# A change to a kernel

A Trainium2 kernel in Tile for eight cores. Each change is traced through the code before it is run; then its result is given, and at the end why.

## The inputs

From the reference program:

~~~python
kernel_name = 'mk_prb_d1_jaxref_r2_07ff84'
_drawn_inputs = setup_float32
def setup_float32(seed: int=0):
    np.random.seed(seed)
    _w = jnp.asarray
    def _L0_attn_setup():
        import jax, jax.numpy as jnp
        import numpy as np
        N_HEAD = 16
        Q_DIM = 64
        V_DIM = 64
        WINDOW = 129
        DIL = 1
        key = jax.random.key(0)
        ks = jax.random.split(key, 9)
        B, N, E = (1, 1024, 512)
        s = 0.02
        return {'x': jax.random.normal(ks[0], (B, N, E), jnp.float32), 'Wq': jax.random.normal(ks[1], (E, N_HEAD * Q_DIM), jnp.float32) * s, 'bq': jax.random.normal(ks[2], (N_HEAD * Q_DIM,), jnp.float32) * s, 'Wk': jax.random.normal(ks[3], (E, N_HEAD * Q_DIM), jnp.float32) * s, 'bk': jax.random.normal(ks[4], (N_HEAD * Q_DIM,), jnp.float32) * s, 'Wv': jax.random.normal(ks[5], (E, N_HEAD * V_DIM), jnp.float32) * s, 'bv': jax.random.normal(ks[6], (N_HEAD * V_DIM,), jnp.float32) * s, 'Wo': jax.random.normal(ks[7], (N_HEAD * V_DIM, E), jnp.float32) * s, 'bo': jax.random.normal(ks[8], (E,), jnp.float32) * s}
    _L0_attn_in = _L0_attn_setup()
    def _L0_ffn_setup():
        import jax, jax.numpy as jnp
        import numpy as np
        D_MODEL = 512
        M = 64
        INNER = 16
        key = jax.random.key(0)
        ks = jax.random.split(key, 9)
        def init(k, shape, fan_in):
            bound = 1.0 / np.sqrt(fan_in)
            return jax.random.uniform(k, shape, jnp.float32, -bound, bound)
        x = jax.random.normal(ks[0], (16, 2048, D_MODEL), dtype=jnp.float32)
        Win = init(ks[1], (D_MODEL, M), D_MODEL)
        bin_ = init(ks[2], (M,), D_MODEL)
        W1 = init(ks[3], (M, INNER), 1)
        b1 = init(ks[4], (M, INNER), 1)
        W2 = init(ks[5], (M, INNER), INNER)
        b2 = init(ks[6], (M,), INNER)
        Wout = init(ks[7], (M, D_MODEL), M)
        bout = init(ks[8], (D_MODEL,), M)
        return {'x': x, 'Win': Win, 'bin_': bin_, 'W1': W1, 'b1': b1, 'W2': W2, 'b2': b2, 'Wout': Wout, 'bout': bout}
    _L0_ffn_in = _L0_ffn_setup()
    _d = {'L0_attn_x': _L0_attn_in['x'], 'L0_attn_Wq': _L0_attn_in['Wq'], 'L0_attn_bq': _L0_attn_in['bq'], 'L0_attn_Wk': _L0_attn_in['Wk'], 'L0_attn_bk': _L0_attn_in['bk'], 'L0_attn_Wv': _L0_attn_in['Wv'], 'L0_attn_bv': _L0_attn_in['bv'], 'L0_attn_Wo': _L0_attn_in['Wo'], 'L0_attn_bo': _L0_attn_in['bo'], 'L0_ffn_Win': _L0_ffn_in['Win'], 'L0_ffn_bin_': _L0_ffn_in['bin_'], 'L0_ffn_W1': _L0_ffn_in['W1'], 'L0_ffn_b1': _L0_ffn_in['b1'], 'L0_ffn_W2': _L0_ffn_in['W2'], 'L0_ffn_b2': _L0_ffn_in['b2'], 'L0_ffn_Wout': _L0_ffn_in['Wout'], 'L0_ffn_bout': _L0_ffn_in['bout']}
    _x0 = _d['L0_attn_x']
    _d['L0_attn_x'] = jax.random.normal(jax.random.fold_in(jax.random.key(0), 1), (8, 1024, 512), dtype=_x0.dtype)
    del _x0
    return _d
def setup_float32(seed=0):
    import zlib
    import numpy as np
    out = dict(_drawn_inputs(seed))
    spreads = {}
    factors = {'L0_attn_bq': 25.596,
     'L0_attn_bk': 41.617,
     'L0_attn_bv': 4.228,
     'L0_attn_bo': 3.025,
     'L0_ffn_bin_': 8.0}
    for name, (base, spread) in spreads.items():
        noise = np.random.default_rng([zlib.crc32(name.encode()), seed]).standard_normal(out[name].shape)
        drawn = base * np.exp(spread * noise) if base else spread * noise
        out[name] = jnp.asarray(drawn.astype(out[name].dtype))
    for name, factor in factors.items():
        out[name] = (out[name] * factor).astype(out[name].dtype)
    return out
def setup_inputs():
    return {k: jnp.asarray(v).astype(jnp.bfloat16) for k, v in setup_float32(0).items()}
~~~

## The kernel

This version passes the check below.

~~~python
import concourse.bass as bass
import concourse.tile as tile
from concourse import mybir
from concourse.libnrt import PhysicalAddress, get_dma_mask_from_physical, logical_to_physical_core_id
from concourse.masks import make_identity
BF = mybir.dt.bfloat16
F32 = mybir.dt.float32
AF = mybir.ActivationFunctionType
ALU = mybir.AluOpType
AX = mybir.AxisListType
ENG = mybir.EngineType
def input_shard_spec():
    return {"L0_attn_x": (("core_a", "core_b", "hbm"), None, None)}
def root_of(arm):
    rank = arm.logical % 8
    return rank, logical_to_physical_core_id(arm.logical - rank, arm.node_id_4)
def kernel(tc, ins, outs):
    nc = tc.nc
    out = outs[0]
    g = {k.replace("L0_attn_", "").replace("L0_ffn_", ""): v for k, v in ins.items()}
    N, E = 1024, 512
    groups = [list(range(8))]
    nc.scalar.preload_act_table_set("natural_log_exp_and_others")
    with (
        tc.sbuf_pool(name="const", bufs=1) as cp,
        tc.sbuf_pool(name="work", bufs=2) as wp,
        tc.psum_pool(name="ps", bufs=2) as pp,
        tc.psum_pool(name="psacc", bufs=1) as pa,
    ):
        x_sb = cp.tile([128, 8, E], BF, name="x_sb")
        wv = cp.tile([128, 4, 1024], BF, name="wv")
        wq = cp.tile([128, 4, 1024], BF, name="wq")
        wk = cp.tile([128, 4, 1024], BF, name="wk")
        wo = cp.tile([128, 8, E], BF, name="wo")
        win = cp.tile([128, 4, 64], BF, name="win")
        woa = cp.tile([128, E], BF, name="woa")
        wob = cp.tile([128, E], BF, name="wob")
        brow = cp.tile([32, 128], BF, name="brow")
        bcol = cp.tile([128, 32], F32, name="bcol")
        w12 = cp.tile([128, 3, 16], BF, name="w12")
        fcol = cp.tile([128, 2], BF, name="fcol")
        ident = cp.tile([128, 128], BF, name="ident")
        ones = cp.tile([128, 64], BF, name="ones")
        halves = cp.tile([128, 2], BF, name="halves")
        eps = cp.tile([128, 1], F32, name="eps")
        c768 = cp.tile([128, 1], F32, name="c768")
        xnT = cp.tile([128, 4, 64 + N], BF, name="xnT")
        V = cp.tile([128, 9, 1024], BF, name="V")
        qT = cp.tile([128, 8, N], BF, name="qT")
        kT = cp.tile([128, 8, 64 + N + 64], BF, name="kT")
        make_identity(nc, ident[:])
        nc.vector.memset(eps[:], 1e-5)
        nc.vector.memset(c768[:], 768.0)
        nc.vector.memset(ones[:], 1.0)
        nc.vector.memset(halves[:], 0.0)
        nc.vector.memset(halves[0:64, 0:1], 1.0)
        nc.vector.memset(halves[64:128, 1:2], 1.0)
        xv = g["x"][0].rearrange("(t p) e -> p t e", p=128)
        wr = {n: g[n][:, :].rearrange("(k p) f -> p k f", p=128) for n in ("Wv", "Wk", "Wq", "Wo", "Win")}
        dma, gdma = nc.sync.dma_start, nc.gpsimd.dma_start
        dma(out=x_sb[:, 0:1, :], in_=xv[:, 0:1, :])
        dma(out=x_sb[:, 1:2, :], in_=xv[:, 1:2, :])
        dma(out=wv[:, :, 0:512], in_=wr["Wv"][:, :, 0:512])
        dma(out=x_sb[:, 2:4, :], in_=xv[:, 2:4, :])
        dma(out=x_sb[:, 4:8, :], in_=xv[:, 4:8, :])
        dma(out=win[:], in_=wr["Win"])
        dma(out=wv[:, :, 512:], in_=wr["Wv"][:, :, 512:])
        dma(out=wk[:], in_=wr["Wk"])
        dma(out=wq[:], in_=wr["Wq"])
        for h in range(2):
            sl = slice(64 * h, 64 * h + 64)
            for j, n in enumerate(("W1", "b1", "W2")):
                gdma(out=w12[sl, j, :], in_=g[n][:, :])
            for j, n in enumerate(("bin_", "b2")):
                gdma(out=fcol[sl, j : j + 1], in_=g[n][:].unsqueeze(1))
        for j, n in enumerate(("bq", "bk", "bv")):
            gdma(out=brow[8 * j : 8 * j + 8, :], in_=g[n][:].rearrange("(a b) -> a b", b=128))
        for j, n in enumerate(("bo", "bout")):
            gdma(out=brow[24 + 4 * j : 28 + 4 * j, :], in_=g[n][:].rearrange("(a b) -> a b", b=128))
        dma(out=wo[:], in_=wr["Wo"])
        dma(out=woa[0:64, :], in_=g["Wout"][:, :])
        dma(out=wob[64:128, :], in_=g["Wout"][:, :])
        nc.gpsimd.memset(V[0:64, 0, :], 0.0)
        nc.gpsimd.memset(V[64:128, 8, :], 0.0)
        nc.gpsimd.memset(kT[:, :, 0:64], 0.0)
        nc.gpsimd.memset(kT[:, :, 64 + N :], 0.0)
        nc.gpsimd.memset(woa[64:128, :], 0.0)
        nc.gpsimd.memset(wob[0:64, :], 0.0)
        bvT = cp.tile([128, 8], BF, name="bvT")
        bocol = cp.tile([128, 4], F32, name="bocol")
        ccol = cp.tile([128, 4], BF, name="ccol")
        crow = cp.tile([4, 128], BF, name="crow")
        C = cp.tile([128, 8, 8], F32, name="C")
        s_sb = cp.tile([128, 512], BF, name="s_sb")
        gacc = cp.tile([128, 512], F32, name="gacc")
        gT = cp.tile([128, 512], BF, name="gT")
        w12f = cp.tile([128, 3, 16], F32, name="w12f")
        gcon = cp.tile([128, 3], F32, name="gcon")
        gcb = cp.tile([128, 16], F32, name="gcb")
        cb = cp.tile([128, E], BF, name="cb")
        esum = cp.tile([128, 32], F32, name="esum")
        recv = cp.tile([128, 8, 7, E], BF, name="recv")
        xns = {}
        def stats(t):
            st = wp.tile([128, 6], F32, name="st")
            mv = wp.tile([128, 2], F32, name="mv")
            rs = wp.tile([128, 1], F32, name="rs")
            nc.vector.bn_stats(st[:], x_sb[:, t, :])
            nc.vector.bn_aggr(mv[:], st[:])
            nc.scalar.activation(rs[:], mv[:, 1:2], AF.Ln, bias=eps[:])
            nc.scalar.activation(rs[:], rs[:], AF.Exp, scale=-0.5)
            xns[t] = mv, rs
        segp = pa.tile([128, 4, 16], F32, name="segp", tag="num")
        def norm_tile(t):
            mv, rs = xns.pop(t)
            xn = wp.tile([128, E], BF, name="xn")
            nc.vector.tensor_scalar(xn[:], x_sb[:, t, :], mv[:, 0:1], rs[:], ALU.subtract, ALU.mult)
            pt = pp.tile([128, 4, 128], BF, name="pt", tag="mm")
            for k in range(4):
                nc.tensor.transpose(pt[:, k, :], xn[:, k * 128 : (k + 1) * 128], ident[:])
            for k in range(4):
                nc.tensor.matmul(
                    segp[:, k, 2 * t : 2 * t + 2], xn[:, k * 128 : (k + 1) * 128], halves[:], start=True, stop=True
                )
            nc.scalar.copy(xnT[:, :, 64 + t * 128 : 192 + t * 128], pt[:])
            if t == 7:
                nc.scalar.copy(xnT[:, :, 0:64], pt[:, :, 64:128])
        def bias_cols():
            pb = pp.tile([128, 32], BF, name="pb", tag="mm")
            nc.tensor.transpose(pb[:], brow[:], ident[0:32, 0:32])
            nc.vector.tensor_copy(bcol[:], pb[:])
            nc.vector.tensor_copy(bvT[:], pb[:, 16:24])
            nc.vector.tensor_tensor(bocol[:], bcol[:, 24:28], bcol[:, 28:32], ALU.add)
        def v_half(t, c, copy):
            p = pp.tile([128, 512], F32, name="pv", tag="mm")
            for k in range(4):
                nc.tensor.matmul(
                    p[:], xnT[:, k, t * 128 : t * 128 + 128], wv[:, k, c * 512 : c * 512 + 512],
                    start=k == 0, stop=k == 3,
                )
            sl = slice(c * 512, c * 512 + 512)
            if t == 0:
                copy(V[0:64, 8, sl], p[0:64, :])
                copy(V[64:128, 0, sl], p[64:128, :])
            else:
                copy(V[:, t, sl], p[:])
        def outside_sums():
            seg = cp.tile([128, 4, 18], F32, name="seg")
            nc.vector.memset(seg[:], 0.0)
            nc.vector.tensor_copy(seg[:, :, 1:17], segp[:])
            tot = cp.tile([128, 4], F32, name="tot")
            nc.vector.tensor_reduce(tot[:], seg[:], AX.X, ALU.add)
            pair = cp.tile([128, 4, 9], F32, name="pairs")
            sp2 = seg[:].rearrange("p k (a b) -> p k a b", b=2)
            nc.vector.tensor_tensor(pair[:], sp2[:, :, :, 0], sp2[:, :, :, 1], ALU.add)
            win8 = cp.tile([128, 4, 8], F32, name="win8")
            nc.vector.tensor_tensor(win8[:], pair[:, :, 0:8], pair[:, :, 1:9], ALU.add)
            xo = cp.tile([128, 4, 8], BF, name="xo")
            nc.vector.tensor_tensor(xo[:], tot[:].unsqueeze(2).broadcast_to((128, 4, 8)), win8[:], ALU.subtract)
            return xo
        def outside_v(xo):
            pc = pp.tile([128, 8, 8], F32, name="pc", tag="mm")
            for u in range(8):
                for k in range(4):
                    nc.tensor.matmul(
                        pc[:, u, :], wv[:, k, u * 128 : u * 128 + 128], xo[:, k, :], start=k == 0, stop=k == 3
                    )
            nc.vector.tensor_copy(C[:], pc[:])
        def qk_tile(w, b0, dst, off, u, lo, n, act=False):
            p = pp.tile([128, 512], F32, name="pqk", tag="mm")
            for k in range(4):
                nc.tensor.matmul(
                    p[:, :n], w[:, k, u * 128 : u * 128 + 128], xnT[:, k, 64 + lo : 64 + lo + n],
                    start=k == 0, stop=k == 3,
                )
            d, b = dst[:, u, off + lo : off + lo + n], bcol[:, b0 + u : b0 + u + 1]
            if act:
                nc.scalar.activation(d, p[:, :n], AF.Identity, bias=b)
            else:
                nc.vector.tensor_scalar(d, p[:, :n], b, None, ALU.add)
        def k_tile(u, lo, n, act=False):
            qk_tile(wk, 8, kT, 64, u, lo, n, act)
        def q_tile(u, lo, n, act=False):
            qk_tile(wq, 0, qT, 0, u, lo, n, act)
        def ffn_in():
            ps = pp.tile([128, 512], F32, name="ps", tag="mm")
            for k in range(4):
                for h in range(2):
                    nc.tensor.matmul(
                        ps[64 * h : 64 * h + 64, :], win[:, k, :], xnT[:, k, 64 + 512 * h : 576 + 512 * h],
                        start=k == 0, stop=k == 3, skip_group_check=True,
                    )
            nc.vector.tensor_copy(w12f[:], w12[:])
            nc.vector.tensor_scalar(w12f[:, 1, :], w12f[:, 1, :], -1.0, None, ALU.mult)
            nc.vector.tensor_copy(gcon[:, 0:2], fcol[:])
            nc.vector.tensor_tensor(gcb[:], w12[:, 1, :], w12[:, 2, :], ALU.mult)
            nc.vector.tensor_reduce(gcon[:, 2:3], gcb[:], AX.X, ALU.add)
            nc.vector.tensor_tensor(gcon[:, 2:3], gcon[:, 2:3], gcon[:, 1:2], ALU.add)
            nc.scalar.activation(s_sb[:], ps[:], AF.Identity, bias=gcon[:, 0:1])
        def ffn_hidden(h):
            uu = wp.tile([128, 512], BF, name="uu")
            nc.vector.tensor_scalar(
                uu[:], s_sb[:], w12f[:, 0, h : h + 1], w12f[:, 1, h : h + 1], ALU.mult, ALU.max
            )
            if h == 0:
                nc.vector.tensor_scalar(gacc[:], uu[:], w12f[:, 2, 0:1], gcon[:, 2:3], ALU.mult, ALU.add)
            else:
                nc.vector.scalar_tensor_tensor(
                    (gT if h == 15 else gacc)[:], uu[:], w12f[:, 2, h : h + 1], gacc[:], ALU.mult, ALU.add
                )
        def consts():
            pk = pp.tile([128, 4], F32, name="pk", tag="mm")
            for k in range(4):
                for u in range(8):
                    nc.tensor.matmul(
                        pk[:, k : k + 1], wo[:, u, k * 128 : k * 128 + 128], bvT[:, u : u + 1],
                        start=u == 0, stop=u == 7,
                    )
            nc.vector.tensor_tensor(ccol[:], pk[:], bocol[:], ALU.add)
        def consts_row():
            pr = pp.tile([4, 128], BF, name="pr", tag="mm")
            nc.tensor.transpose(pr[:], ccol[:], ident[:])
            nc.vector.tensor_copy(crow[:], pr[:])
        def consts_all():
            p = pp.tile([128, E], F32, name="pcb", tag="mm")
            for k in range(4):
                nc.tensor.matmul(
                    p[:, k * 128 : k * 128 + 128], ident[0:4, k : k + 1].broadcast_to((4, 128)), crow[:],
                    start=True, stop=True,
                )
            nc.vector.tensor_copy(cb[:], p[:])
        def bias_x(t):
            nc.gpsimd.tensor_tensor(x_sb[:, t, :], x_sb[:, t, :], cb[:], ALU.add)
        est = {}
        def scores(un):
            i, h = divmod(un, 2)
            sp = pa.tile([128, 2, 2, 512], F32, name="sp")
            for vv in range(2):
                for v in range(2):
                    u = 4 * h + 2 * vv + v
                    for s in range(2):
                        for r in range(2):
                            nc.tensor.matmul(
                                sp[:, r, vv, (2 * v + s) * 128 : (2 * v + s) * 128 + 128],
                                kT[64 * r : 64 * r + 64, u, (i + s) * 128 : (i + s) * 128 + 128],
                                qT[64 * r : 64 * r + 64, u, i * 128 : i * 128 + 128],
                                start=True, stop=True,
                            )
            e = wp.tile([128, 2, 4, 2, 128], BF, name="e", bufs=4)
            for vv in range(2):
                nc.scalar.activation(
                    e[:, :, 2 * vv : 2 * vv + 2, :, :].rearrange("p r v s q -> p r (v s q)"), sp[:, :, vv, :],
                    AF.Exp, accum_out=esum[:, 2 * un + vv : 2 * un + vv + 1],
                )
            for r in range(2):
                for s in range(2):
                    sg = 1 - 2 * s
                    nc.gpsimd.affine_select(
                        e[:, r, :, s, :], e[:, r, :, s, :], pattern=[[0, 4], [-sg, 128]],
                        compare_op=ALU.is_ge, fill=1.0, base=0, channel_multiplier=sg,
                    )
            est[un] = e
        def both_pieces(un):
            ez = wp.tile([128, 2, 4, 128], BF, name="ez")
            e = est[un]
            nc.vector.tensor_tensor(ez[:], e[:, :, :, 0, :], e[:, :, :, 1, :], ALU.add)
            est[un] = e, ez
        aT = {}
        nums = {}
        def attend(un):
            i, h = divmod(un, 2)
            e, ez = est.pop(un)
            num = pa.tile([128, 4, 128], F32, name="num")
            zp = pa.tile([128, 4, 128], F32, name="zp")
            for r in range(2):
                nc.tensor.matmul(
                    zp[64 * r : 64 * r + 64, :, :], ones[:], ez[:, r, :, :], start=True, stop=True,
                    skip_group_check=True,
                )
            for j in range(4):
                for s in range(2):
                    for r in range(2):
                        c0 = (2 * (4 * h + j) + r) * 64
                        nc.tensor.matmul(
                            num[64 * r : 64 * r + 64, j, :], V[:, i + s, c0 : c0 + 64], e[:, r, j, s, :],
                            start=s == 0, stop=s == 1, skip_group_check=True,
                        )
            L = wp.tile([128, 512], F32, name="L")
            R = wp.tile([128, 4, 128], F32, name="R")
            nc.scalar.activation(L[:], zp[:].rearrange("p a b -> p (a b)"), AF.Ln, bias=c768[:])
            nc.scalar.activation(R[:].rearrange("p a b -> p (a b)"), L[:], AF.Exp, scale=-1.0)
            nums[un] = num, R
        def finish(un):
            i, h = divmod(un, 2)
            num, R = nums.pop(un)
            if h == 0:
                aT[i] = wp.tile([128, 8, 128], BF, name="aT")
            for j in range(4):
                u = 4 * h + j
                nc.vector.scalar_tensor_tensor(
                    aT[i][:, u, :], num[:, j, :], C[:, u, i : i + 1], R[:, j, :], ALU.add, ALU.mult
                )
        ot = {}
        def project(i, cols=((0, 512),)):
            wo_f = woa if i < 4 else wob
            o = wp.tile([128, E], BF, name="o", bufs=3)
            for c0, n in cols:
                p = pp.tile([128, 512], F32, name="po", tag="mm")
                nc.tensor.matmul(
                    p[:, :n], gT[:, (i % 4) * 128 : (i % 4) * 128 + 128], wo_f[:, c0 : c0 + n], start=True, stop=False
                )
                for u in range(8):
                    nc.tensor.matmul(p[:, :n], aT[i][:, u, :], wo[:, u, c0 : c0 + n], start=False, stop=u == 7)
                nc.vector.tensor_tensor(o[:, c0 : c0 + n], p[:, :n], x_sb[:, i, c0 : c0 + n], ALU.add)
            ot[i] = o
            aT.pop(i)
        def send(cc, i, c0=0, n=E, sem=None):
            rows, cols = slice(i * 128, i * 128 + 128), slice(c0, c0 + n)
            sem = cc.sems[i] if sem is None else sem
            o = ot[i]
            nc.sync.dma_start(out=out[0, rows, cols], in_=o[:, cols])
            for arm in tc.SwitchCoreId([ENG.Pool, ENG.SP], n=256):
                rank, root = root_of(arm)
                pa0 = PhysicalAddress.from_phys(root % 128, node_id=arm.node_id_4)
                if rank:
                    cc.remote_dma(
                        recv[:, i, rank - 1, cols], o[:, cols], remote_sem=sem, pid=pa0.pnc, routing_id=pa0.rid,
                        dma_engine_mask=get_dma_mask_from_physical(int(arm) % 128, root),
                    )
                else:
                    inc = 0
                    for r in range(1, 8):
                        src = logical_to_physical_core_id(arm.logical + r, arm.node_id_4)
                        inc += bin(get_dma_mask_from_physical(src, root)).count("1")
                    if i == 0:
                        cc.wait_entry_barrier(synchronizes=[recv[:]])
                    cc.wait_inc(sem, inc, acquire=[recv[:, i, :, cols]])
                    nc.sync.dma_start(
                        out=out[1:8, rows, cols].rearrange("b p e -> p b e"), in_=recv[:, i, :, cols]
                    )
        with tc.manual_schedule(engines={ENG.PE, ENG.SP, ENG.Pool, ENG.Activation, ENG.DVE}):
            warm = pp.tile([128, 512], F32, name="warm", tag="mm")
            for _ in range(20):
                nc.tensor.matmul(warm[:, 0:128], ident[:], ident[:], start=True, stop=True)
            vc = nc.scalar.copy
            stats(0)
            stats(1)
            norm_tile(0)
            norm_tile(1)
            for t in (1, 2, 3):
                v_half(t, 0, vc)
                if t < 3:
                    stats(t + 1)
                    norm_tile(t + 1)
            for t in range(4, 8):
                stats(t)
                norm_tile(t)
            v_half(4, 0, vc)
            ffn_in()
            v_half(0, 0, vc)
            hidden = iter(range(16))
            for t in (1, 2, 3, 4, 0):
                v_half(t, 1, vc)
                ffn_hidden(next(hidden))
            bias_cols()
            for u in range(8):
                k_tile(u, 0, 512, True)
                ffn_hidden(next(hidden))
            xo = outside_sums()
            for u in range(4):
                q_tile(u, 0, 512, u % 2 == 0)
                for h in [h for _, h in zip(range(1), hidden)]:
                    ffn_hidden(h)
            scores(0)
            for u in range(4, 8):
                q_tile(u, 0, 512)
            scores(1)
            outside_v(xo)
            consts()
            both_pieces(0)
            lo4, hi4 = range(4), range(4, 8)
            def quad(f, lo, us, n=256):
                return [(4 * n, lambda u=u: f(u, lo, n)) for u in us]
            def vs(t):
                return [(2048, lambda c=c: v_half(t, c, nc.vector.tensor_copy)) for c in range(2)]
            fill = (
                quad(k_tile, 512, lo4) + quad(k_tile, 512, hi4) + quad(q_tile, 512, lo4) + quad(q_tile, 512, hi4)
                + quad(k_tile, 768, lo4) + vs(5) + quad(k_tile, 768, hi4) + quad(q_tile, 768, lo4, 128)
                + vs(6) + quad(q_tile, 768, hi4, 128) + quad(q_tile, 896, lo4, 128) + vs(7)[:1]
                + quad(q_tile, 896, hi4, 128) + vs(7)[1:]
            )
            amount = {0: 4, 1: 4, 2: 2, 3: 5, 4: 2, 5: 5, 6: 2, 7: 5, 8: 2, 9: 5, 10: 2, 11: 4}
            done = 0
            goal = 0
            with tc.collective(replica_groups=groups, shared_outs=[recv[:]], sems=9) as cc:
                for p in range(16):
                    i, h = divmod(p, 2)
                    if p < 14:
                        scores(p + 2)
                    if h == 1 and i >= 1:
                        send(cc, i - 1)
                    if p == 0:
                        consts_row()
                    goal += 1024 * amount.get(p, 9)
                    first = True
                    while fill and done + fill[0][0] <= goal:
                        n, f = fill.pop(0)
                        f()
                        done += n
                        if first and p:
                            finish(p - 1)
                            first = False
                    if first and p:
                        finish(p - 1)
                    if p == 0:
                        consts_all()
                    if p < 8:
                        bias_x(p)
                    if p < 15:
                        both_pieces(p + 1)
                    attend(p)
                    if h == 0 and i >= 1:
                        project(i - 1)
                finish(15)
                project(7, ((0, 256), (256, 256)))
                send(cc, 7, 0, 256)
                send(cc, 7, 256, 256, cc.sems[8])
~~~

## The check

Each version is built for the chip and then run in the instruction-level simulator with its race detector on. The run must end, and the outputs must be finite and agree with the reference within bounds. A version can fail by a data race, a semaphore race, a deadlock, NaN or inf, wrong values, a read of memory that it has not written, or a refusal by the build. The simulator fills memory that was never written with NaN and refuses most reads of bytes that still belong to an earlier tile. Tile gives a tile its slot at its first write; tiles of one tag take their slots in the order in which the code first writes them, while other ready work may be reordered; a deadlock over slots is found when the kernel is built.

## Change 1, to the kernel above

~~~diff
--- before.py
+++ after.py
@@ -102,9 +102,9 @@
         recv = cp.tile([128, 8, 7, E], BF, name="recv")
         xns = {}
         def stats(t):
-            st = wp.tile([128, 6], F32, name="st")
-            mv = wp.tile([128, 2], F32, name="mv")
-            rs = wp.tile([128, 1], F32, name="rs")
+            st = wp.tile([128, 6], F32, name="st", bufs=4)
+            mv = wp.tile([128, 2], F32, name="mv", bufs=4)
+            rs = wp.tile([128, 1], F32, name="rs", bufs=4)
             nc.vector.bn_stats(st[:], x_sb[:, t, :])
             nc.vector.bn_aggr(mv[:], st[:])
             nc.scalar.activation(rs[:], mv[:, 1:2], AF.Ln, bias=eps[:])
@@ -267,16 +267,23 @@
             est[un] = e, ez
         aT = {}
         nums = {}
-        def attend(un):
-            i, h = divmod(un, 2)
-            e, ez = est.pop(un)
-            num = pa.tile([128, 4, 128], F32, name="num")
+        def denominators(un):
+            e, ez = est[un]
             zp = pa.tile([128, 4, 128], F32, name="zp")
             for r in range(2):
                 nc.tensor.matmul(
                     zp[64 * r : 64 * r + 64, :, :], ones[:], ez[:, r, :, :], start=True, stop=True,
                     skip_group_check=True,
                 )
+            L = wp.tile([128, 512], F32, name="L")
+            R = wp.tile([128, 4, 128], F32, name="R")
+            nc.scalar.activation(L[:], zp[:].rearrange("p a b -> p (a b)"), AF.Ln, bias=c768[:])
+            nc.scalar.activation(R[:].rearrange("p a b -> p (a b)"), L[:], AF.Exp, scale=-1.0)
+            nums[un] = R
+        def numerators(un):
+            i, h = divmod(un, 2)
+            e, _ = est.pop(un)
+            num = pa.tile([128, 4, 128], F32, name="num")
             for j in range(4):
                 for s in range(2):
                     for r in range(2):
@@ -285,14 +292,7 @@
                             num[64 * r : 64 * r + 64, j, :], V[:, i + s, c0 : c0 + 64], e[:, r, j, s, :],
                             start=s == 0, stop=s == 1, skip_group_check=True,
                         )
-            L = wp.tile([128, 512], F32, name="L")
-            R = wp.tile([128, 4, 128], F32, name="R")
-            nc.scalar.activation(L[:], zp[:].rearrange("p a b -> p (a b)"), AF.Ln, bias=c768[:])
-            nc.scalar.activation(R[:].rearrange("p a b -> p (a b)"), L[:], AF.Exp, scale=-1.0)
-            nums[un] = num, R
-        def finish(un):
-            i, h = divmod(un, 2)
-            num, R = nums.pop(un)
+            R = nums.pop(un)
             if h == 0:
                 aT[i] = wp.tile([128, 8, 128], BF, name="aT")
             for j in range(4):
@@ -343,18 +343,22 @@
             for _ in range(20):
                 nc.tensor.matmul(warm[:, 0:128], ident[:], ident[:], start=True, stop=True)
             vc = nc.scalar.copy
-            stats(0)
-            stats(1)
+            for t in range(3):
+                stats(t)
             norm_tile(0)
             norm_tile(1)
-            for t in (1, 2, 3):
-                v_half(t, 0, vc)
-                if t < 3:
-                    stats(t + 1)
-                    norm_tile(t + 1)
+            v_half(1, 0, vc)
+            norm_tile(2)
+            stats(3)
+            v_half(2, 0, vc)
+            stats(4)
+            norm_tile(3)
+            stats(5)
+            v_half(3, 0, vc)
             for t in range(4, 8):
-                stats(t)
                 norm_tile(t)
+                if t < 6:
+                    stats(t + 2)
             v_half(4, 0, vc)
             ffn_in()
             v_half(0, 0, vc)
@@ -395,6 +399,7 @@
             with tc.collective(replica_groups=groups, shared_outs=[recv[:]], sems=9) as cc:
                 for p in range(16):
                     i, h = divmod(p, 2)
+                    denominators(p)
                     if p < 14:
                         scores(p + 2)
                     if h == 1 and i >= 1:
@@ -402,26 +407,19 @@
                     if p == 0:
                         consts_row()
                     goal += 1024 * amount.get(p, 9)
-                    first = True
                     while fill and done + fill[0][0] <= goal:
                         n, f = fill.pop(0)
                         f()
                         done += n
-                        if first and p:
-                            finish(p - 1)
-                            first = False
-                    if first and p:
-                        finish(p - 1)
                     if p == 0:
                         consts_all()
                     if p < 8:
                         bias_x(p)
                     if p < 15:
                         both_pieces(p + 1)
-                    attend(p)
+                    numerators(p)
                     if h == 0 and i >= 1:
                         project(i - 1)
-                finish(15)
                 project(7, ((0, 256), (256, 256)))
                 send(cc, 7, 0, 256)
                 send(cc, 7, 256, 256, cc.sems[8])
~~~

### Trace

1. The diff, hunk by hunk.
   - `stats`: tags `st`, `mv` and `rs` go from 2 to 4 slots in `wp`.
   - `attend` is cut in two. `denominators(un)` holds `zp`, `L` and `R`. `numerators(un)` holds `num` and the body of the old `finish`. `nums[un]` now holds only `R`.
   - Start-up: `stats` runs ahead of `norm_tile` by up to three tiles, and `v_half(1..3, 0)` is interleaved differently.
   - Loop: `denominators(p)` heads each trip, the `finish(p - 1)` calls go, `numerators(p)` takes `attend(p)`'s place, and `finish(15)` goes.
   - Touched: PSUM tags `num`, `zp`; SBUF tags `st`, `mv`, `rs`, `L`, `R`, `aT`, `e`, `ez`.

2. Does SBUF still hold the pools? In bytes per partition, with tiles padded to 32:
   - Large constants: `x_sb`, `wv`, `wq`, `wk`, `wo` take 40960, `xnT` 8704, `V` 18432, `qT` 16384, `kT` 18432 and `recv` 57344, which makes 160256.
   - From `win` to `c768` the small ones add 3552. From `bvT` to `esum` they add 6144. `seg`, `tot`, `pairs`, `win8` and `xo` add 672. The running total is 170624.
   - Work: `xn` 2048, `uu` 2048, `e` 16384, `ez` 4096, `L` 4096, `R` 4096, `aT` 4096, `o` 3072, which makes 39936. The three statistics tags were 192 and become 384.
   - The new total is 210944. The Trainium skill's SBUF page gives about 208 KiB usable, so about 1,900 bytes remain. Any hidden allocation is not printed; the change itself adds 192 bytes.

3. Does PSUM still hold its tiles? `mm` takes 2 banks, `num` (with `segp`) 1, `sp` (2·2·512 fp32) 4 and `zp` 1. That is 8 of 8, and neither a tile nor a slot count in PSUM changed.

4. Can start-up lock over the statistics slots? In code order: `stats` 0, 1, 2; `norm_tile` 0, 1; `v_half(1)`; norm 2; stats 3; `v_half(2)`; stats 4; norm 3; stats 5; `v_half(3)`; norm 4; stats 6; norm 5; stats 7; norm 6; norm 7.
   - At most three pairs are live (0, 1, 2). With two slots, `mv` of tile 2 would need tile 0's slot before `norm_tile(0)` on the same DVE queue; four slots remove that.
   - Slot 0 is taken again by stats 4, and its last reader, the `tensor_scalar` in `norm_tile(0)`, stands earlier in the code.
   - Slots 1, 2 and 3 go to stats 5, 6 and 7, after norms 1, 2 and 3. Norm 3 precedes stats 7.
   - `xns.pop(t)` always finds its key: `for t in range(4, 8)` with `if t < 6: stats(t + 2)` makes 6 and 7 before norms 6 and 7.

5. Do the early statistics wait on a DMA that itself waits? `stats(2)` needs `x_sb[:, 2:4, :]`, which the sync queue loads after the first half of `wv`. Those loads wait on nothing that DVE computes, so the cost is time only.

6. Does each early `v_half` find its columns of `xnT`? Tile `t` is stored at `64 + t * 128`.
   - `v_half(1)` reads 128..255, which is x rows 64..191, tiles 0 and 1; both are normed.
   - `v_half(2)` reads rows 192..319, tiles 1 and 2; norm 2 comes just before.
   - `v_half(3)` reads rows 320..447, tiles 2 and 3; norm 3 precedes it.
   - `v_half(4)` and `v_half(0)` follow norm 7, which also writes `xnT[:, :, 0:64]`. No column is read unwritten.

7. Does `denominators(p)` meet a tuple in `est[p]`? At p = 0, `both_pieces(0)` ran before the loop. At p = 1, trip 0 ran `both_pieces(1)`. At p = 15, trip 14 did so under `if p < 15`. `scores(p + 2)` stores a bare `e` under another key. `numerators` pops the tuple, after `denominators` only looked at it.

8. Slots of the loop tiles, trips 0, 8 and 15.
   - `e`, four slots: at trip 8 the live ones are 8, 9 and, after `scores(10)`, 10. Tile 10 takes the slot of tile 6, last read in `numerators(6)`, an earlier line.
   - `ez`, two slots: `ez(9)` is written in trip 8 over the slot of `ez(7)`, read at the head of trip 7.
   - `zp`, one slot: `zp(8)` needs the `Ln` of `zp(7)`, an ACT instruction earlier in the code.
   - `L` and `R`: `R(8)` reuses the slot of `R(6)`, last read inside `numerators(6)`.
   - `num`, one slot: `num(0)` follows `segp`, last read in `outside_sums()`. `num(8)` follows the four `scalar_tensor_tensor` reads of `num(7)`, now in the same call that wrote it.
   - `aT`, two slots: at trip 8 `numerators(8)` first writes `aT[4]` while `aT[3]` awaits `project(3)` in the same trip. The slot is `aT[2]`'s, released by `project(2)` in trip 6.

   In every case the releasing access stands before the new first write, so program order on the engines is itself free of a cycle.

9. Does moving `finish` earlier read something unready? `finish(0)` formerly ran in trip 1. In trip 0 it reads `C`, copied in `outside_v(xo)` before the loop, and `R(0)`, made at the trip's head. `numerators(p)` stands where `attend(p)` stood, after the same fills, so `V[:, i + s, ...]` has the same writers ahead. `project(i - 1)` at p = 2i needs both halves of `aT[i-1]`: trips 2i-2 and 2i-1 wrote them. `project(7)` follows `numerators(15)`, whose body holds the removed `finish(15)`.

10. Could PE and DVE wait on each other across the trip boundary? PE's `denominators(p+1)` waits for `ez(p+1)`, which DVE does before `finish(p)`. `finish(p)` waits for PE's `num(p)`, issued before `zp(p+1)`. ACT runs `Ln(p)` and `Exp` for `R(p)` before the `Exp` of `scores(p+2)`, matching PE's order of `zp` and then `sp`. No cycle appears.

11. PSUM bits and banks. The two halves of `zp` start at partitions 0 and 64, in different quadrants, each with `start=True, stop=True`. In `num`, each `j` closes with s = 1 before the next `j` opens in that bank and quadrant, so the bit clearing that the Trainium skill's PSUM page describes spares finished data. `num`, `zp` and `sp` have separate banks, and Tile orders ACT's and DVE's reads against PE's writes in each.

12. Do collective waits shift? Pool's own sequence (`affine_select`, `send`, `bias_x`) is unaltered, since `denominators` issues nothing on Pool or SP. `ot[i - 1]` is still filled in trip 2i and sent in trip 2i+1, with the same semaphores and counts.

13. Are operands and names sound? The moved instructions keep their operands and engines. No remaining line calls `attend` or `finish`, and `R = nums.pop(un)` matches `nums[un] = R`. The arithmetic is the same, so values should not move.

14. Weighing: no fault was found. The riskiest new access is the extra live `mv`/`rs` at start-up, closed by `bufs=4` against at most three live. Next is `finish(0)` in trip 0, closed by `outside_v(xo)` ahead of the loop. The small SBUF margin is the remaining doubt, with 192 bytes of growth against about 1,900 left. The forecast is a pass.

Verdict before the run: it passes the check (chance of passing: 93 in 100).

### Result

The version passed the check.

## Why change 1 passed

A near version deadlocked:

~~~text
concourse.bass_interp.DeadlockException: Deadlock detected!
Tile mv_224 (needed by I-227, InstBNStatsAggregate from kernel.py::109) is waiting for a slot of tag 'mv' (without tag= or offset=, a tile's tag is its name) of pool 'work' (bufs=2); all of that tag's slots are held by mv_210, mv_217.
If the tiles on a line above must be live at the same time, raise bufs= for their tag or give some of them another tag.
Core 0, ins I-228, InstActivation from kernel.py::110 deadlocked waiting for instruction I-227, InstBNStatsAggregate from kernel.py::109 to complete in instruction I-228
[cut]
~~~

From that version to this one:

~~~diff
--- before.py
+++ after.py
@@ -103,7 +103,7 @@
         xns = {}
         def stats(t):
-            st = wp.tile([128, 6], F32, name="st")
-            mv = wp.tile([128, 2], F32, name="mv")
-            rs = wp.tile([128, 1], F32, name="rs")
+            st = wp.tile([128, 6], F32, name="st", bufs=4)
+            mv = wp.tile([128, 2], F32, name="mv", bufs=4)
+            rs = wp.tile([128, 1], F32, name="rs", bufs=4)
             nc.vector.bn_stats(st[:], x_sb[:, t, :])
             nc.vector.bn_aggr(mv[:], st[:])
~~~

The place most likely to break was start-up. The new `for t in range(3): stats(t)` makes three `mv` and three `rs` tiles before `norm_tile(0)` issues the `tensor_scalar` that last reads the first pair. `bufs=4` on those tags keeps it right: counted by hand, at most three pairs are live at once.

The near version had these lines without `bufs=4`. Its message names tag `mv` of pool `work` with `bufs=2`: `mv_224`, needed by I-227 (InstBNStatsAggregate), waits while `mv_210` and `mv_217` hold both slots. Those are the tiles of `stats(0)` and `stats(1)`. The reader that would free one stands later on the same manually ordered DVE queue, behind I-227. I-228, the `Ln` activation, only waits on I-227.

The rule, from the message and the code: a tag whose tiles are first written and last read on one manually ordered queue needs as many slots as tiles live at once in that queue's issue order. The unchanged kernel met it with two slots, because `stats(0)`, `stats(1)` were followed by `norm_tile(0)`.

`st` is freed by its own `bn_aggr`, so two slots likely suffice there.

Elsewhere, `numerators(p)` reads `num` in the call that writes it, and `C` is written before the loop.

On a chip. No chip run of this version is shown, and a pass in the simulator leaves that open.

The trace in hindsight. The forecast was right. Step 4 decided it: it counted three live pairs and said that with two slots "`mv` of tile 2 would need tile 0's slot before `norm_tile(0)` on the same DVE queue", which is the deadlock that the near version reported. The sums of step 2 recount to 170624, 39936 and 384, in all 210944, leaving about 1,900 of about 208 KiB. The slot turns of step 8 also recount: `e` 10 over 6, `ez` 9 over 7, `R` 8 over 6, `aT[4]` over `aT[2]`. The pass settles step 2's open doubt about a hidden allocation, for the build only. Step 14's doubt was the same one. No step rested on a guess.

To carry over. When a producer is hoisted ahead of its consumer on one manually ordered engine queue, count the tiles of each tag live before the first releasing read, and compare that count with `bufs`.
